# A change to a kernel

A Trainium2 kernel in raw Bass. Each change is traced through the code before it is run; then its result is given, and at the end why.

## The inputs

From the reference program:

~~~python
kernel_name = 'mk_decoder_preln_d4_seqx_r8_1fc3be'
~~~

The reference program's inputs, by name, type and shape:

~~~text
x: float32 [4, 256, 256]
ctx_1024: float32 [4, 256, 128]
fside_BxS2xS2_0: float32 [4, 256, 256]
fside_BxSx2_0: float32 [4, 256, 2]
L0_attn_norm_w: float32 [256]
L0_attn_in_proj_w: float32 [6448, 256]
L0_attn_conv_w: float32 [3072, 4]
L0_attn_conv_b: float32 [3072]
L0_attn_dt_bias: float32 [48]
L0_attn_A_log: float32 [48]
L0_attn_D_param: float32 [48]
L0_attn_inner_norm_w: float32 [3072]
L0_attn_out_proj_w: float32 [256, 3072]
L0_attn_conv_state: float32 [1, 3072, 3]
L0_attn_ssm_state: float32 [1, 48, 128, 64]
L0_xattn_Wq: float32 [128, 128]
L0_xattn_bq: float32 [128]
L0_xattn_Wk: float32 [128, 128]
L0_xattn_bk: float32 [128]
L0_ffn_gate_w: float32 [256, 64]
L0_ffn_gate_proj: float32 [64, 256, 96]
L0_ffn_up_proj: float32 [64, 256, 96]
L0_ffn_down_proj: float32 [64, 96, 256]
L1_attn_Wq: float32 [256, 256]
L1_attn_bq: float32 [256]
L1_attn_Wk: float32 [256, 256]
L1_attn_bk: float32 [256]
L1_attn_Wv: float32 [256, 256]
L1_attn_bv: float32 [256]
L1_attn_Wo: float32 [256, 256]
L1_attn_bo: float32 [256]
L1_xattn_in_proj_w: float32 [256, 128]
L1_xattn_conv_w: float32 [256, 4]
L1_xattn_conv_b: float32 [256]
L1_xattn_x_proj_w: float32 [40, 256]
L1_xattn_dt_proj_w: float32 [256, 8]
L1_xattn_dt_proj_b: float32 [256]
L1_xattn_A_log: float32 [256, 16]
L1_xattn_D: float32 [256]
L1_ffn_weight: float32 [256, 256]
L1_ffn_bias: float32 [256]
L2_attn_Wq: float32 [256, 256]
L2_attn_Wk: float32 [64, 256]
L2_attn_Wv: float32 [64, 256]
L2_attn_Wo: float32 [256, 256]
L2_ffn_w_r: float32 [256]
L2_ffn_b_r: float32 []
L2_ffn_w1: float32 [256, 1024]
L2_ffn_b1: float32 [1024]
L2_ffn_w2: float32 [1024, 256]
L2_ffn_b2: float32 [256]
L3_attn_W_in: float32 [8224, 256]
L3_attn_W_out: float32 [256, 2048]
L3_attn_gamma: float32 [2048]
L3_attn_beta: float32 [2048]
L3_attn_D: float32 [32, 64]
L3_xattn_Wq: float32 [256, 256]
L3_xattn_Wkv: float32 [128, 512]
L3_xattn_Wout: float32 [256, 256]
L3_xattn_bout: float32 [256]
L3_ffn_wg: float32 [256, 8]
L3_ffn_w1: float32 [8, 128, 256]
L3_ffn_w2: float32 [8, 256, 128]
~~~

## The kernel

This version passes the check below. Parts that the changes do not touch are left out, as marked.

~~~python
from contextlib import ExitStack
import numpy as np
import concourse.bass as bass
from concourse import mybir
F32 = mybir.dt.float32
BF16 = mybir.dt.bfloat16
ALU = mybir.AluOpType
ACT = mybir.ActivationFunctionType
AX = mybir.AxisListType.X
P = 128
B = 4
S = 256
# ... lines 13 to 27 left out
class Stage:
# ... lines 29 to 32 left out
    def sem(self, *names):
        new = [self.nc.alloc_semaphore(f"{self.name}_{n}", num=SEM_BASE + len(self.sems) + i)
               for i, n in enumerate(names)]
        self.sems += new
        return new if len(new) > 1 else new[0]
    def sbuf(self, name, shape, dtype=F32):
        return self.stack.enter_context(self.nc.sbuf_tensor(f"{self.name}_{name}", shape, dtype))
# ... lines 40 to 52 left out
    def link(instruction):
        count[0] += 1
        instruction.then_inc(sem, 1)
        engine.wait_ge(sem, count[0])
        return instruction
# ... lines 58 to 63 left out
def normalize(nc, g, loads=(), rms=False, early=None, ones_in=()):
    if not rms:
        return normalize_by_halves(nc, g, loads, early, ones_in)
    res, xn, xT = g["res"], g["xn"], g["xT"]
    with Stage(nc, f"ln{g['stage']}") as st:
# ... lines 69 to 75 left out
        v_chain, var_ready, a_chain, rstd_ready, xn_ready, transposed, copied, added = st.sem(
# ... lines 77 to 80 left out
        with st.block() as block:
# ... lines 82 to 130 left out
            def _(act):
                nc.scalar.preload_act_table_set(EXP_LN)
                for turn in range(1, 2 + rms):
                    for to in ones_in[:1] if turn == 1 else ones_in[1:]:
                        n, groups = to.shape[0], to.shape[1]
# ... lines 136 to 139 left out
                    nc.scalar.activation(rstd[:, :], logv[:, :], ACT.Exp, scale=-0.5).then_inc(rstd_ready, 1)
# ... lines 141 to 145 left out
            def _(pool):
                if rms:
                    for t in range(NT):
                        pool.wait_ge(xn_ready, t + 1)
                        nc.gpsimd.tensor_tensor(res[:, t, :], res[:, t, :], xn[:, t, :], ALU.add).then_inc(added, 1)
# ... lines 151 to 159 left out
def normalize_by_halves(nc, g, loads, early, ones_in):
    res, xn, xT = g["res"], g["xn"], g["xT"]
    H = NT // 2
    with Stage(nc, f"ln{g['stage']}") as st:
# ... lines 164 to 171 left out
        stats_done, moments, root, half_root, refine, rstd, shifted, xn_v, xn_a, transposed, w_in, var_ready, log_done = st.sem(
            "stats_done", "moments", "root", "half_root", "refine", "rstd", "shifted", "xn_v", "xn_a", "transposed",
            "w_in", "var_ready", "log_done")
        with st.block() as block:
# ... lines 176 to 184 left out
            def _(dve):
                def stat(t):
                    nc.vector.bn_stats(stats[:, t, :], res[:, t, :]).then_inc(stats_done, 1)
# ... lines 188 to 192 left out
                def guess(h):
# ... lines 194 to 255 left out
            def _(act):
                nc.scalar.preload_act_table_set(EXP_LN)
                for h in range(2):
                    at = slice(h * H, (h + 1) * H)
                    act.wait_ge(var_ready, h + 1)
                    nc.scalar.activation(logv[:, at], var[:, at], ACT.Ln).then_inc(log_done, 1)
                    act.wait_ge(log_done, h + 1)
                    nc.scalar.activation(y[:, 0, at], logv[:, at], ACT.Exp, scale=-0.5).then_inc(root, 1)
                for h in range(2):
                    act.wait_ge(rstd, h + 1)
                    act.wait_ge(shifted, h + 1)
                    for t in (h * H + 2, h * H + 3):
                        nc.scalar.activation(xn[:, t, :], res[:, t, :], ACT.Identity, bias=shift[:, t:t + 1],
                                             scale=y[:, 1, t:t + 1]).then_inc(xn_a, 1)
                act.wait_ge(transposed, 2)
                nc.scalar.copy(xT[:, :, 1, :], pt[:, 1, :, 0:S])
                act.wait_ge(transposed, B)
                nc.scalar.copy(xT[:, 1, B - 1, :], pt[:, B - 1, 1, 0:S])
            @block.tensor
            def _(pe):
                for b in range(B):
# ... lines 277 to 280 left out
                    for k in range(KT):
                        for t in range(ST):
                            last = nc.tensor.transpose(pt[:, b, k, t * P:(t + 1) * P],
                                                       xn[:, ST * b + t, k * P:(k + 1) * P], g["ident"][:, :])
# ... lines 285 to 287 left out
HQ = 16
# ... lines 289 to 291 left out
def mamba2(nc, g):
    I = g["in"]
    with Stage(nc, "l0w") as wst:
# ... lines 295 to 298 left out
        heads = wst.sbuf("heads", [L0_H, 2])
        pick = wst.sbuf("pick", [102, P], BF16)
        rowsL = wst.sbuf("rowsL", [102, 2, L0_HQ, S], BF16)
        rowsR = wst.sbuf("rowsR", [102, 2, L0_HQ, S], BF16)
        normalize(nc, g, [(heads[:, :], I["l0_heads"]), (w_in[:, :, :], I["l0_w_in"]), (chan[:, :, :], I["l0_chan"]),
                          (pick[:, :], I["l0_pick"])],
# ... lines 305 to 311 stand in the diff
    U = B * L0_J
    FIRST, END = -4, U + 8
    NROWS = 6
# ... lines 315 to 341 left out
    with Stage(nc, "l0") as st:
# ... lines 343 to 347 left out
        dec = st.sbuf("dec", [P, 2, 2, SC])
        ec = st.sbuf("ec", [P, 2, S])
        gg = st.sbuf("gg", [P, 2, SC])
# ... lines 351 to 355 left out
        m3 = st.sbuf("m3", [P, 2, SC])
# ... lines 357 to 362 left out
        dt, bT, hc = xn[0:L0_H, 0:6, :], xn[:, 6, :], xn[:, 7, :]
# ... lines 364 to 366 left out
        pd = st.psum("pd", [P, 2, 512])
        ph = st.psum("ph", [P, 512])
        py = st.psum("py", [P, 512])
        po = st.psum("po", [P, 512])
        (h0_in, w_out_in, rows, pool_chain, neg_exp, neg_done) = st.sem(
            "h0_in", "w_out_in", "rows", "pool_chain", "neg_exp", "neg_done")
        (x_proj, ident_done, edge_done, tap_done, th_done, xf_done, pt_written, pt_read, pd_done, ph_done,
         dec_done, ec_done, gg_done, hc_done, xd_done, py_done, y_done, sq_done, sum_done, z_done, thz_done,
         sz_done, yg_done, out_done, sg_done) = st.sem(
# ... lines 376 to 383 stand in the diff
            def _(sp):
                sp.dma_start(h0[:, :], I["l0_h0"]).then_inc(h0_in, 16)
                for b in range(B):
                    sp.wait_ge(split_done, b + 1)
                    if b >= 2:
                        sp.wait_ge(ph_done, (b - 1) * L0_J)
                    for i in range(3):
                        sp.dma_start(rowsR[i:i + 97:32, b % 2, :, :], cs[:, i, :]).then_inc(rows, 16)
                        sp.dma_start(rowsL[i + 3:i + 100:32, b % 2, :, :], cs[:, 3 + i, :]).then_inc(rows, 16)
# ... lines 393 to 398 left out
            def _(pe):
# ... lines 400 to 402 left out
                def project(out, c0, w, b):
                    for k in range(KT):
                        last = nc.tensor.matmul(out, w_in[:, k, c0:c0 + w], xT[:, k, b, :],
                                                start=(k == 0), stop=(k == KT - 1))
                    return last
                for n in range(FIRST, END):
# ... lines 409 to 413 left out
                    if has(u):
# ... lines 415 to 417 left out
                        for t in range(ST):
                            last = nc.tensor.transpose(pt[:, t * P:(t + 1) * P], xf[:, u % RX, t * P:(t + 1) * P],
                                                       ident[:, :])
                        last.then_inc(pt_written, 1)
# ... lines 422 to 428 stand in the diff
                        left, right = rowsL[:, b % 2, :, :], rowsR[:, b % 2, :, :]
# ... lines 430 to 445 stand in the diff
                                         start=True, stop=True).then_inc(ph_done, 1)
                    u = n - 3
                    if has(u):
                        b, j = divmod(u, L0_J)
                        pe.wait_ge(gg_done, u + 1)
                        if u >= 1:
                            pe.wait_ge(y_done, u)
                        for e in range(2):
                            half = slice(e * L0_HD, (e + 1) * L0_HD)
                            nc.tensor.matmul(py[half, 0:S], xtok[:, u % 2, 0, half], gg[:, e, 0:S],
                                             start=True, stop=False)
                        for e in range(2):
                            half = slice(e * L0_HD, (e + 1) * L0_HD)
                            last = nc.tensor.matmul(py[half, P:S], xtok[:, u % 2, 1, half], gg[:, e, S:SC],
# ... lines 460 to 465 left out
                    if has(u):
# ... lines 467 to 470 left out
                        if j == 0 and b >= 1:
                            pe.wait_ge(res_done, ST * b)
# ... lines 473 to 501 left out
            def _(act):
                nc.scalar.activation(neg_a[:, :], heads[:, 1:2], ACT.Exp).then_inc(neg_exp, 1)
                for n in range(FIRST, END):
# ... lines 505 to 510 left out
                    if has(n):
# ... lines 512 to 516 left out
                        nc.scalar.activation(acc[:, n % RA, :], px[:, 0:S], ACT.Identity,
                                             bias=chan[:, n % L0_J, 4:5], scale=chan[:, n % L0_J, 3:4]
# ... lines 519 to 526 left out
                    if has(u):
# ... lines 528 to 530 left out
                        nc.scalar.copy(xtok[:, u % 2, :, :], pt[:, 0:S].rearrange("p (t c) -> p t c", t=ST)
                                       ).then_inc(pt_read, 1)
                        act.wait_ge(pd_done, u + 1)
# ... lines 534 to 542 stand in the diff
                        act.wait_ge(y_done, u + 1)
                        if j == 0:
                            if b >= 2:
                                act.wait_ge(res_done, ST * (b - 1))
# ... lines 547 to 555 left out
                    if has(u):
# ... lines 557 to 559 left out
                        nc.scalar.activation(thz[:, u % 2, :], pz[:, 0:S], ACT.Tanh, scale=0.5).then_inc(thz_done, 1)
# ... lines 561 to 564 left out
                    if b is not None:
                        if 3 in ks:
                            if b >= 1:
                                act.wait_ge(split_done, b)
                            nc.scalar.activation(dt[:, 0, :], pt[0:L0_H, S:2 * S], ACT.Identity,
                                                 bias=heads[:, 0:1]).then_inc(pt_read, 1)
                        if 4 in ks:
                            act.wait_ge(pt_read, pt_at["element", n - 1] + 1)
                            nc.scalar.activation(dt[:, 1, :], dt[:, 0, :], ACT.Abs).then_inc(dt_act, 1)
                        if 5 in ks:
                            act.wait_ge(dt_act, 3 * b + 1)
                            nc.scalar.activation(dt[:, 2, :], dt[:, 1, :], ACT.Exp, scale=-1.0).then_inc(dt_act, 1)
# ... lines 577 to 582 left out
                        if 12 in ks:
                            if b >= 2:
                                act.wait_ge(gg_done, (b - 1) * L0_J)
                            nc.scalar.copy(m3[:, b % 2, 0:S], pt[:, S:2 * S]).then_inc(pt_read, 1)
                        if 14 in ks:
                            nc.scalar.copy(m3[:, b % 2, S:SC], pt[:, S:S + P]).then_inc(pt_read, 1)
                    if bn is not None and kn == 4:
                        nc.scalar.copy(small[:, 0, :], pt[:, S:S + ST]).then_inc(pt_read, 1)
                    if (b is not None and 6 in ks) or (bn is not None and kn == 6):
                        nc.scalar.preload_act_table_set(EXP_LN)
                        if b is not None:
                            act.wait_ge(dt_act, 3 * b + 2)
                            nc.scalar.activation(dt[:, 3, :], dt[:, 2, :], ACT.Ln, bias=1.0).then_inc(dt_act, 1)
                        if bn is not None:
                            act.wait_ge(ms_done, bn + 1)
                            nc.scalar.activation(small[:, 2, :], small[:, 1, :], ACT.Ln).then_inc(log_done, 1)
                            act.wait_ge(log_done, bn + 1)
                            nc.scalar.activation(small[:, 3, :], small[:, 2, :], ACT.Exp,
                                                 scale=-0.5).then_inc(guess, 1)
# ... lines 602 to 638 left out
            def _(dve):
                link = in_order(dve, v_chain)
                dt_steps = [0]
                def dt_link(instruction):
                    dt_steps[0] += 1
                    instruction.then_inc(dt_dve, 1)
# ... lines 645 to 650 left out
                for n in range(FIRST, END):
                    b, k = norm_step(n)
                    if b is not None and k == 7:
                        dve.wait_ge(guess, b + 1)
                        newton_rsqrt(nc, link, small[:, 3, :], small[:, 1, :], small[:, 4, :])
                        dve.wait_ge(out_done, (b + 1) * L0_J)
                        for t in range(ST):
                            nc.vector.scalar_tensor_tensor(
                                out=res4(res)[:, b, t, :], in0=po[:, t * D:(t + 1) * D], scalar=small[:, 3, t:t + 1],
                                in1=res4(res)[:, b, t, :], op0=ALU.mult, op1=ALU.add).then_inc(res_done, 1)
                    v = n - 3
                    if has(v):
                        bv, jv = divmod(v, L0_J)
                        dve.wait_ge(ec_done, v + 1)
# ... lines 665 to 672 stand in the diff
                                                m3[:, bv % 2, None, :].broadcast_to([P, 2, SC]),
                                                ALU.mult).then_inc(gg_done, 1)
                    if has(n):
                        dve.wait_ge(edge_done, n + 1)
                        tap(n, 0)
                    w = n - 4
                    if has(w):
                        dve.wait_ge(thz_done, w + 1)
# ... lines 681 to 711 left out
                    if b is not None and k == 5:
                        dve.wait_ge(pt_read, pt_at["element", n - 1] + 1)
                        nc.vector.tensor_scalar(small[:, 1, :], small[:, 0, :], 1.0 / L0_I, LN_EPS, ALU.mult,
                                                ALU.add).then_inc(ms_done, 1)
                    b, ks = dt_step(n)
                    for k in ks:
                        if k == 8:
                            dve.wait_ge(dt_act, 3 * b + 3)
# ... lines 720 to 723 left out
                        else:
                            dve.wait_ge(dt_dve, dt_steps[0])
# ... lines 726 to 745 left out
                        if k == 17:
                            nc.vector.tensor_scalar(cs[:, 5, :], cs[:, 2, :], -1.0, None,
                                                    ALU.mult).then_inc(split_done, 1)
def res4(res):
    return res[:, :, :].rearrange("p (b t) d -> p b t d", b=B)
def warm_up(nc, out, identb, maskT, n=WARM_UP):
    for _ in range(n):
        nc.tensor.matmul(out, identb[:, :], maskT[:, :], start=True, stop=True)
# ... lines 754 to 760 left out
    nc.vector.tensor_scalar(parts[4], parts[1], -1.0, None, ALU.mult)
    nc.vector.tensor_scalar(parts[5], parts[2], -1.0, None, ALU.mult).then_inc(done, 1)
# ... lines 763 to 779 stand in the diff
    with Stage(nc, "l0xw") as wst:
        w = wst.sbuf("w", [CTX, 2, CTX])
        bias = wst.sbuf("bias", [CTX, 2])
        normalize(nc, g, [(w[:, :, :], I["l0x_w"]), (bias[:, :], I["l0x_b"]), (g["ctxT"][:, :, :], I["ctxT"])])
        with Stage(nc, "l0x") as st:
# ... lines 785 to 792 left out
            proj, qk_done, energy, max_done, att_done, v_chain, scaled, transp, attT_done, mixed, added = st.sem(
                "proj", "qk_done", "energy", "max_done", "att_done", "v_chain", "scaled", "transp", "attT_done",
                "mixed", "added")
            with st.block() as block:
                @block.tensor
                def _(pe):
                    for b in range(B + 1):
# ... lines 800 to 813 left out
                        if b >= 1:
# ... lines 815 to 818 left out
                            for m in range(KT):
                                for n in range(KT):
                                    last = nc.tensor.transpose(pT[:, i % 2, n, m * P:(m + 1) * P],
                                                               att[:, i % 2, m, n * P:(n + 1) * P], g["ident"][:, :])
# ... lines 823 to 856 left out
                def _(dve):
                    link = in_order(dve, v_chain)
                    for b in range(B + 1):
# ... lines 860 to 868 left out
                        if b >= 1:
                            dve.wait_ge(mixed, b)
                            now = res4(res)[:, b - 1, :, :]
                            nc.vector.tensor_tensor(now, now, po[:, (b - 1) % 2, :, :], ALU.add).then_inc(added, 1)
MOE_E, MOE_F, MOE_N, MOE_RING = 64, 96, 48, 6
MOE_BIG = 2.0 ** 63
def mixture(nc, g):
    res, xT, I = g["res"], g["xT"], g["in"]
    TOK = B * S
    with Stage(nc, "moe") as wst:
# ... lines 879 to 886 left out
        with Stage(nc, "moee") as st:
# ... lines 888 to 924 left out
            logits, v_chain, shifted, prob_done, xb_done, zeroed = st.sem(
                "logits", "v_chain", "shifted", "prob_done", "xb_done", "zeroed")
            (cast, g_done, u_done, g_read, u_read, exp_done, one_plus, ln_done, inv_done, gated, h_done,
             o_done, o_act, o_dve, used, summed, rounded) = st.sem(
                "cast", "g_done", "u_done", "g_read", "u_read", "exp_done", "one_plus", "ln_done",
                "inv_done", "gated", "h_done", "o_done", "o_act", "o_dve", "used", "summed", "rounded")
            with st.block() as block:
# ... lines 932 to 939 left out
                def _(pool):
# ... lines 941 to 952 left out
                    for i in range(U):
                        pool.wait_ge(exp_done, i + 1)
# ... lines 955 to 994 left out
                def _(act):
                    for k in range(KT):
                        nc.scalar.copy(xb[:, k, :], xT[:, k, :, :].rearrange("p b s -> p (b s)")).then_inc(xb_done, 1)
                    act.wait_ge(shifted, 1)
                    nc.scalar.activation(prob[:, :, :], rest[:, :, :], ACT.Exp).then_inc(prob_done, 1)
                    for i in range(U + LAG):
                        if i < U:
# ... lines 1002 to 1007 left out
                            nc.scalar.activation(ex[:, i % 4, :], gb[:, i % 4, :], ACT.Exp,
                                                 scale=-1.0).then_inc(exp_done, 1)
# ... lines 1010 to 1017 left out
                        if 1 <= i <= U:
# ... lines 1019 to 1024 left out
                            nc.scalar.activation(ex[:, j % 4, :], lx[:, j % 2, :], ACT.Exp,
                                                 scale=-1.0).then_inc(inv_done, 1)
# ... lines 1027 to 1117 left out
def project_heads(nc, g, name, items, v, stacks, qparts, kparts, HD, carried, tables_of=()):
# ... lines 1119 to 1122 left out
    heads, hd = vaug.shape[2], vaug.shape[3] - 1
    with Stage(nc, name) as st:
# ... lines 1125 to 1132 left out
        proj, taken, qf_done, split_done, v_chain, v_proj, v_done = st.sem(
# ... lines 1134 to 1138 left out
        with st.block() as block:
# ... lines 1140 to 1164 left out
            def _(act):
                slots = [(stack, n) for n in range(stacks[0].shape[1]) for stack in stacks]
                for u in steps:
# ... lines 1168 to 1185 left out
                    if u < len(slots):
                        stack, n = slots[u]
                        flat = stack[:, n, :, :].rearrange("p h t -> p (h t)").bitcast(F32)
                        nc.scalar.activation(flat, g["ones"][:, 0:1].broadcast_to([P, flat.shape[1]]), ACT.Copy,
                                             scale=0.0).then_inc(cleared, 1)
# ... lines 1191 to 1201 left out
            def _(dve):
# ... lines 1203 to 1216 left out
                def rotate(u):
                    (w, ws, bias, tables, src, out), half = units[u]
                    width = w.shape[2]
                    now = qf[0:width, u % 2, :]
# ... lines 1221 to 1229 left out
                def split(u):
                    (w, ws, bias, tables, src, out), half = units[u]
                    width = w.shape[2]
                    now = qf[0:width, u % 2, :]
# ... lines 1234 to 1275 left out
def attend(nc, g, name, H, HD, NKV, causal, scale, qparts, kparts, stacks, vaug, w_out, b_out, carried):
    res, ident, identb = g["res"], g["ident"], g["identb"]
# ... lines 1278 to 1288 left out
    with Stage(nc, name) as st:
# ... lines 1290 to 1320 left out
        with st.block() as block:
# ... lines 1322 to 1373 left out
                            last = nc.tensor.matmul(pS[:, at % 2, k, q0:q0 + P], identb[:, :], g["maskT"][:, :],
                                                    start=False, stop=True)
# ... lines 1376 to 1437 left out
            def _(act):
                for i in STEPS:
                    at = i - LAG
                    if 0 <= at < N:
# ... lines 1442 to 1444 left out
                        if causal:
                            nc.scalar.activation(ex[:, at % XR, 0, :], pS[:, at % 2, 0, :], ACT.Exp, scale=scale)
                            nc.scalar.activation(ex[:, at % XR, 1, P:S], pS[:, at % 2, 1, P:S], ACT.Exp,
                                                 scale=scale).then_inc(exp_done, 1)
# ... lines 1449 to 1534 left out
    I, xT = g["in"], g["xT"]
# ... lines 1536 to 1552 left out
    I, xT = g["in"], g["xT"]
# ... lines 1554 to 1573 left out
    I, xT = g["in"], g["xT"]
# ... lines 1575 to 1610 left out
        link(nc.vector.scalar_tensor_tensor(out=out, in0=turns[:, :], scalar=-PI_A, in1=ang[:, :],
                                            op0=ALU.mult, op1=ALU.add))
# ... lines 1613 to 1621 left out
    res, xn, I = g["res"], g["xn"], g["in"]
# ... lines 1623 to 1631 left out
            exp_done = st.sem("exp_done")
# ... lines 1633 to 1855 left out
                            last = nc.tensor.matmul(py[:, n, :], g["ident"][:, :], hc[:, i % R, q, :],
                                                    start=(c == 0 and n == 0 and q == 0),
                                                    stop=(c == NCH - 1 and n == M1_ET - 1 and q == CH - 1))
# ... lines 1859 to 1862 left out
def ternary(nc, g):
    res, xT, I = g["res"], g["xT"], g["in"]
    with Stage(nc, "l1fw") as wst:
# ... lines 1866 to 1868 left out
        with Stage(nc, "l1f") as st:
# ... lines 1870 to 1875 left out
            v_chain, q_done, turned, qT_done, outp, added, summed = st.sem(
# ... lines 1877 to 1919 left out
def half_tokens(nc, g, ahead):
    res, xT, I = g["res"], g["xT"], g["in"]
    with Stage(nc, "l2fw") as wst:
# ... lines 1923 to 1928 left out
        before = wst.sbuf("before", [P, ST, S])
        normalize(nc, g, [(w_r[:, :, :], I["l2f_wr"]), (b_r[:, :], I["l2f_br"]), (before[:, :, :], I["before"]),
                          (w1[:, :, :], I["l2f_w1"]), (b1[:, :], I["l2f_b1"])])
        with Stage(nc, "l2f") as st:
# ... lines 1933 to 1966 left out
            with st.block() as block:
# ... lines 1968 to 1995 left out
                            nc.tensor.transpose(po[0:NT, 0, 0:P], score[:, :], g["ident"][:, :]).then_inc(turned, 1)
# ... lines 1997 to 2014 left out
                def _(act):
# ... lines 2016 to 2020 left out
                    for n in range(2):
                        act.wait_ge(angle, n + 1)
                        nc.scalar.activation(rope[:, n, :], rope[:, n, :], ACT.Sin,
                                             scale=1.0 if n == 0 else meta[:, 1:2]).then_inc(sine, 1)
                @block.vector
                def _(dve):
# ... lines 2027 to 2033 left out
                    for t in range(NT):
                        now = row[:, (t // ST) * S:(t // ST + 1) * S]
# ... lines 2036 to 2057 left out
def top_experts(nc, g):
    res, xT, I = g["res"], g["xT"], g["in"]
# ... lines 2060 to 2160 left out
def quant_experts(nc, g):
    res, xT, I, ctxT = g["res"], g["xT"], g["in"], g["ctxT"]
    ident, identb, ones = g["ident"], g["identb"], g["ones"]
    LAST = 2 * B - 1
    with Stage(nc, "l2xw") as wst:
        wgu = wst.sbuf("wgu", [P, KT, B, S])
        normalize(nc, g, [(wgu[:, :, :, :], I["l2x_gu"])])
        with Stage(nc, "l2x") as st:
# ... lines 2169 to 2209 left out
            with st.block() as block:
# ... lines 2211 to 2296 left out
                def _(act):
                    def root(n, m):
                        act.wait_ge(ratio, n + 1)
                        nc.scalar.activation(m[1], m[0], ACT.Ln).then_inc(log_done, 1)
                        act.wait_ge(log_done, n + 1)
                        nc.scalar.activation(m[2], m[1], ACT.Exp, scale=0.5).then_inc(guess, 1)
                    def scale(u, n):
                        for k in range(kts(u)):
                            last = nc.scalar.activation(sc[:, u, n, k, :], source(u, n, k), ACT.Copy,
                                                        scale=factor(u, n, k))
# ... lines 2307 to 2318 left out
                    def sigmoid(u):
                        act.wait_ge(h_done, u + 1)
                        nc.scalar.activation(sig[:, u, :, :], h[:, u, :, 0:EXP_I], ACT.Exp,
                                             scale=-1.0).then_inc(exp_done, 1)
                        act.wait_ge(exp_done, u + 1)
# ... lines 2324 to 2326 left out
                        nc.scalar.activation(sig[:, u, :, :], sig[:, u, :, :], ACT.Exp,
                                             scale=-1.0).then_inc(sig_done, 1)
# ... lines 2329 to 2498 left out
L3_G = L3_H // HQ
def half_tokens_then_mamba3(nc, g):
    with Stage(nc, "l3w") as wst:
# ... lines 2502 to 2510 left out
        rowsL = wst.sbuf("rowsL", [38, HQ, S], BF16)
        rowsR = wst.sbuf("rowsR", [38, HQ, S], BF16)
        g["stage"] = 9
        normalize(nc, g, early=(w_in_in, 16), ones_in=(rowsL, rowsR))
        m = {"w_in": w_in, "w_out": w_out, "chan": chan, "gw": gw, "sums": sums, "rowsL": rowsL, "rowsR": rowsR,
             "xin": wst.sbuf("xin", [P, KT, S]), "xtok": wst.sbuf("xtok", [P, ST, L3_I]),
             "yz": wst.sbuf("yz", [P, L3_J, S]),
             "squares": wst.sbuf("squares", [P, S])}
        mamba3_ends(nc, g, "l3s", m, None, 0)
        with nc.Fori(0, B - 1) as b:
            mamba3_heads(nc, g, "l3b", m)
            mamba3_ends(nc, g, "l3c", m, b, b + 1)
        mamba3_heads(nc, g, "l3h", m)
# ... lines 2524 to 2530 stand in the diff
    SC = S + P
    with Stage(nc, name) as st:
        bc = st.sbuf("bc", [P, 2, 2, S])
# ... lines 2534 to 2538 left out
        dec = st.sbuf("dec", [P, 2, 2, SC])
        gg = st.sbuf("gg", [P, 2, 2, SC])
# ... lines 2541 to 2543 left out
        pd = st.psum("pd", [P, 2, 512])
        py = st.psum("py", [P, 512])
        ptr = st.psum("ptr", [P, 512])
        (bc_proj, bc_done, z_done, sig_done, sz_done, xtr, xd_done, cb_done, diff_done, exp_done, g_done, y_done,
# ... lines 2548 to 2553 stand in the diff
                for j in range(L3_J + 1):
                    if j < L3_J:
# ... lines 2556 to 2559 left out
                                last = nc.tensor.matmul(pbc[:, n * S:(n + 1) * S],
                                                        w_in[:, k, c0 + j * P:c0 + (j + 1) * P], xin[:, k, :],
                                                        start=(k == 0), stop=(k == KT - 1))
# ... lines 2563 to 2570 stand in the diff
                            last = nc.tensor.matmul(pz[:, 0:S], w_in[:, k, ZC + j * P:ZC + (j + 1) * P],
                                                    xin[:, k, :], start=(k == 0), stop=(k == KT - 1))
                        last.then_inc(z_done, 1)
                        if j >= 1:
                            pe.wait_ge(xd_done, j)
                        for t in range(ST):
                            last = nc.tensor.transpose(ptr[:, t * P:(t + 1) * P], xtok[:, t, j * P:(j + 1) * P],
                                                       ident[:, :])
# ... lines 2579 to 2582 left out
                        for e in range(2):
# ... lines 2584 to 2586 left out
                            last = nc.tensor.matmul(pc[:, e, S:SC], bt[:, P:S], ct[:, P:S], start=True, stop=True)
                        last.then_inc(cb_done, 1)
                    if j >= 1:
# ... lines 2590 to 2593 left out
                        for e in range(2):
# ... lines 2595 to 2597 left out
                            nc.tensor.matmul(py[rows_, 0:S], xtok[:, 0, cols], gg[:, i % 2, e, 0:S],
                                             start=True, stop=False)
                            last = nc.tensor.matmul(py[rows_, P:S], xtok[:, 1, cols], gg[:, i % 2, e, S:SC],
# ... lines 2601 to 2603 left out
            def _(act):
                for j in range(L3_J):
                    act.wait_ge(bc_proj, j + 1)
                    if j >= 2:
# ... lines 2608 to 2614 stand in the diff
                    act.wait_ge(z_done, j + 1)
                    if j >= 2:
                        act.wait_ge(sz_done, j - 1)
                    nc.scalar.activation(sig[:, j % 2, :], pz[:, 0:S], ACT.Tanh,
                                         scale=0.5).then_inc(sig_done, 1)
# ... lines 2620 to 2622 left out
                    nc.scalar.activation(xd[:, j % 2, :], ptr[:, 0:S], ACT.Copy,
                                         scale=chan[:, j, 0:1]).then_inc(xd_done, 1)
# ... lines 2625 to 2628 left out
                    nc.gpsimd.tensor_tensor(yz[:, j, :], ys[:, j % 2, :], sz[:, j % 2, :],
                                            ALU.mult).then_inc(yz_done, 1)
            @block.vector
# ... lines 2632 to 2637 stand in the diff
                        nc.vector.scalar_tensor_tensor(out=sz[:, j % 2, :], in0=sig[:, j % 2, :], scalar=1.0,
                                                       in1=pz[:, 0:S], op0=ALU.add,
                                                       op1=ALU.mult).then_inc(sz_done, 1)
                        dve.wait_ge(exp_done, j + 1)
                        dve.wait_ge(cb_done, j + 1)
                        if j >= 2:
                            dve.wait_ge(y_done, j - 1)
                        nc.vector.tensor_tensor(gg[:, j % 2, :, :], dec[:, j % 2, :, :], pc[:, :, 0:SC],
                                                ALU.mult).then_inc(g_done, 1)
                    if 1 <= j <= L3_J:
# ... lines 2648 to 2653 left out
                    if j >= 2:
                        i = j - 2
                        dve.wait_ge(yz_done, i + 1)
                        if i == 0:
                            nc.vector.tensor_tensor(squares[:, :], yz[:, i, :], yz[:, i, :],
                                                    ALU.mult).then_inc(summed, 1)
                        else:
# ... lines 2661 to 2664 left out
                            nc.vector.tensor_tensor(squares[:, :], squares[:, :], sq[:, i % 2, :],
                                                    ALU.add).then_inc(summed, 1)
def mamba3_ends(nc, g, name, m, end, start):
    res, xT = g["res"], g["xT"]
    w_in, w_out, gw, rowsL, rowsR = m["w_in"], m["w_out"], m["gw"], m["rowsL"], m["rowsR"]
    xin, xtok, yz, squares = m["xin"], m["xtok"], m["yz"], m["squares"]
    XC, ZC, BC, CC, AC = L3_COLS
    NQ = L3_I // 512
    with Stage(nc, name) as st:
# ... lines 2674 to 2681 left out
        (x_in, a_proj, a_exp, v_chain, split_done, rows, proj, taken, used, var_ready, a_chain, guess, scaled,
         gw_ready) = st.sem(
            "x_in", "a_proj", "a_exp", "v_chain", "split_done", "rows", "proj", "taken", "used", "var_ready",
            "a_chain", "guess", "scaled", "gw_ready")
        with st.block() as block:
            @block.gpsimd
            def _(pool):
                if start is not None:
                    nc.gpsimd.tensor_copy(xin[:, :, :], xT[:, :, start, :]).then_inc(x_in, 1)
# ... lines 2691 to 2722 left out
            def _(act):
                if start is not None:
                    act.wait_ge(a_proj, 1)
                    nc.scalar.activation(al[:, 0, :], pa[0:L3_H, 0:S], ACT.Exp).then_inc(a_exp, 1)
                if end is not None:
# ... lines 2728 to 2730 left out
                    nc.scalar.activation(small[:, 5, :], small[:, 4, :], ACT.Exp, scale=-0.5).then_inc(guess, 1)
# ... lines 2732 to 2737 left out
            def _(dve):
                link = in_order(dve, v_chain)
                if start is not None:
# ... lines 2741 to 2743 left out
                    split_rows(nc, link, al[:, 1, :], al[:, 0, :], al[:, 2, :], [cs[:, n, :] for n in range(6)],
                               split_done)
                if end is not None:
# ... lines 2747 to 2752 left out
                    dve.wait_ge(guess, 1)
                    newton_rsqrt(nc, link, small[:, 5, :], small[:, 3, :], small[:, 6, :])
                    link(nc.vector.tensor_scalar(small[:, 7, :], small[:, 0, :], -1.0, None, ALU.mult))
                    for t in range(ST):
                        link(nc.vector.scalar_tensor_tensor(out=tmp[:, t, :], in0=gw[:, 0, :],
                                                            scalar=small[:, 7, t:t + 1], in1=po[:, t, 0:D],
                                                            op0=ALU.mult, op1=ALU.add))
                        link(nc.vector.scalar_tensor_tensor(out=tmp[:, t, :], in0=tmp[:, t, :],
                                                            scalar=small[:, 5, t:t + 1], in1=gw[:, 1, :],
                                                            op0=ALU.mult, op1=ALU.add))
                        nc.vector.tensor_tensor(res4(res)[:, end, t, :], res4(res)[:, end, t, :], tmp[:, t, :], ALU.add)
                if end is None:
                    dve.wait_ge(gw_ready, 1)
                    nc.vector.tensor_copy(gw[:, :, :], po[:, :, 0:D])
            @block.sync
            def _(sp):
                if start is not None:
                    sp.wait_ge(split_done, 1)
                    for q in range(L3_G):
                        for n in range(3):
                            at = 32 * q + n
                            of = slice(q, L3_H, L3_G)
                            sp.dma_start(rowsR[at:at + 1, :, :], cs[of, n, :]).then_inc(rows, 16)
                            sp.dma_start(rowsL[at + 3:at + 4, :, :], cs[of, 3 + n, :]).then_inc(rows, 16)
                    sp.wait_ge(rows, 16 * 6 * L3_G)
STAGES = {0: mamba2, 1: context_mix, 2: mixture, 3: causal_attention, 4: mamba1, 5: ternary, 6: rotary_attention,
          7: quant_experts, 8: half_tokens_then_mamba3, 10: positional_cross, 11: top_experts}
def lay_out(inputs):
# ... lines 2781 to 2786 left out
    def by_dim(heads, hd):
        n = min(P // hd, heads)
        at = np.arange(heads * hd).reshape(heads // n, n, hd)
# ... lines 2790 to 2802 left out
    o = {
        "x": np.ascontiguousarray(v["x"]),
        "ident": np.eye(P, dtype=np.float32),
        "identb": np.eye(P, dtype=np.float32).astype(bf16),
        "maskT": np.where(i[:, None] > i[None, :], NEG, 0.0).astype(bf16),
# ... lines 2808 to 2874 left out
def load_context(nc, g):
    with Stage(nc, "context") as st:
        loaded = st.sem("loaded")
# ... lines 2878 to 2882 left out
def build(nc, I, out, stages=range(12)):
    ctx = ExitStack()
    g = {"in": I}
    def sbuf(name, shape, dtype=F32):
        return ctx.enter_context(nc.sbuf_tensor(name, shape, dtype))
    with ctx:
# ... lines 2889 to 2891 left out
        g["parts"] = [nc.dram_tensor(f"parts_{n}", (3, D, B * S), BF16, kind="Internal").ap() for n in "qk"]
# ... lines 2893 to 2900 left out
        with Stage(nc, "start") as st:
            loaded = st.sem("loaded")
            with st.block() as block:
# ... lines 2904 to 2907 left out
                def _(sp):
                    sp.dma_start(res[:, :, :], I["x"].rearrange("b (t p) d -> p (b t) d", p=P)).then_inc(loaded, 16)
                    sp.dma_start(g["ident"][:, :], I["ident"]).then_inc(loaded, 16)
                    sp.dma_start(g["identb"][:, :], I["identb"]).then_inc(loaded, 16)
                    sp.dma_start(g["maskT"][:, :], I["maskT"]).then_inc(loaded, 16)
# ... lines 2913 to 2922 left out
        with Stage(nc, "end") as st:
            stored = st.sem("stored")
            with st.block() as block:
                @block.sync
                def _(sp):
                    sp.dma_start(out.rearrange("b (t p) d -> p (b t) d", p=P), res[:, :, :]).then_inc(stored, 16)
                    sp.wait_ge(stored, 16)
def kernel(**inputs):
# ... lines 2931 to 2934 left out
    I = {name: nc.dram_tensor(f"in_{name}", a.shape, mybir.dt.from_np(a.dtype), kind="ExternalInput").ap()
# ... lines 2936 to 2940 left out
~~~

## The check

Each version is built for the chip and then run in the instruction-level simulator with its race detector on. The run must end, and the outputs must be finite and agree with the reference within bounds. A version can fail by a data race, a semaphore race, a deadlock, NaN or inf, wrong values, a read of memory that it has not written, or a refusal by the build. The simulator fills memory that was never written with NaN and refuses most reads of bytes that still belong to an earlier tile. The race detector takes semaphore waits and drains, with what follows from them, as order. Queue order serves between TensorE's matmuls and transposes, except in the row-tile case below; on another engine it does not order a compute instruction's write after an earlier compute instruction's read, whatever the distance. It also counts as data races, when nothing orders them, two engines on one PSUM bank and 32-partition quadrant, reads included; two matmuls from different row tiles of one tiling mode into one bank and quadrant; and two Pool instructions in which different Q7 cores both read or both write the same 16 partitions, the cores being counted from each operand's start partition. A wait on an engine's compute instruction covers its earlier compute instructions. Most reads of SBUF or PSUM bytes last written under another tensor's name are refused, padding included.

## Change 1, to the kernel above

~~~diff
--- before.py
+++ after.py
@@ -305,7 +305,7 @@
                   rms=True, ones_in=[rows[:, slot, :, :] for slot in range(2) for rows in (rowsL, rowsR)])
         mamba2_stream(nc, g, w_in, w_out, h0, chan, heads, pick, rowsL, rowsR)
 def mamba2_stream(nc, g, w_in, w_out, h0, chan, heads, pick, rowsL, rowsR):
-    res, xT, xn, ident, identb, maskT = g["res"], g["xT"], g["xn"], g["ident"], g["identb"], g["maskT"]
+    res, xT, xn, ident, maskT = g["res"], g["xT"], g["xn"], g["ident"], g["maskT"]
     I = g["in"]
     SC = S + P
     XC, BC, CC, DT = L0_I, 2 * L0_I, 2 * L0_I + L0_N, 2 * L0_I + 2 * L0_N
@@ -376,8 +376,8 @@
             "x_proj", "ident_done", "edge_done", "tap_done", "th_done", "xf_done", "pt_written", "pt_read", "pd_done",
             "ph_done", "dec_done", "ec_done", "gg_done", "hc_done", "xd_done", "py_done", "y_done", "sq_done",
             "sum_done", "z_done", "thz_done", "sz_done", "yg_done", "out_done", "sg_done")
-        (dt_act, dt_dve, split_done, ms_done, log_done, guess, v_chain, res_done) = st.sem(
-            "dt_act", "dt_dve", "split_done", "ms_done", "log_done", "guess", "v_chain", "res_done")
+        (dt_act, dt_dve, split_done, ms_done, log_done, guess, v_chain, res_done, clipped) = st.sem(
+            "dt_act", "dt_dve", "split_done", "ms_done", "log_done", "guess", "v_chain", "res_done", "clipped")
         EDGE = 7
         with st.block() as block:
             @block.sync
@@ -422,7 +422,7 @@
                         if j == 0:
                             pe.wait_ge(rows, 16 * NROWS * (b + 1))
                         if u >= 1:
-                            pe.wait_ge(dec_done, u)
+                            pe.wait_ge(clipped, u)
                             pe.wait_ge(ec_done, u)
                             pe.wait_ge(hc_done, u)
                         heads2 = (2 * j, 2 * j + 1)
@@ -430,16 +430,12 @@
                         pairs = [(pd[:, e, :], row3(left, h, L0_G, 6), row3(right, h, L0_G, 6))
                                  for e, h in enumerate(heads2)]
                         for out, lhs, rhs in pairs:
-                            nc.tensor.matmul(out[:, 0:S], lhs[:, 0:P], rhs, start=True, stop=False)
+                            nc.tensor.matmul(out[:, 0:S], lhs[:, 0:P], rhs, start=True, stop=True)
                         for out, lhs, rhs in pairs:
-                            nc.tensor.matmul(out[:, S:SC], lhs[:, P:S], rhs[:, P:S], start=False, stop=False)
+                            last = nc.tensor.matmul(out[:, S:SC], lhs[:, P:S], rhs[:, P:S], start=True, stop=True)
+                        last.then_inc(pd_done, 1)
                         two = slice(64 * (j % 2), 64 * (j % 2) + 35)
                         nc.tensor.matmul(ph[:, 0:S], pick[two, :], right[two, j // 2, :], start=True, stop=True)
-                        for out, lhs, rhs in pairs:
-                            last = nc.tensor.matmul(out[:, 0:SC].rearrange("p (n c) -> p n c", c=P)[:, 0:3:2, :],
-                                                    identb[:, :], maskT[:, None, :].broadcast_to([P, 2, P]),
-                                                    start=False, stop=True)
-                        last.then_inc(pd_done, 1)
                         if u == 0:
                             pe.wait_ge(h0_in, 16)
                         nc.tensor.matmul(ph[:, S:2 * S], h0[:, j * P:(j + 1) * P], cT[:, b % 2, :],
@@ -534,9 +530,13 @@
                         if u >= 2:
                             act.wait_ge(gg_done, u - 1)
                             act.wait_ge(hc_done, u - 1)
-                        nc.scalar.activation(dec[:, u % 2, :, :], pd[:, :, 0:SC], ACT.Exp).then_inc(dec_done, 1)
+                        nc.scalar.activation(dec[:, u % 2, :, :], pd[:, :, 0:SC], ACT.Relu, scale=-1.0
+                                             ).then_inc(clipped, 1)
                         act.wait_ge(ph_done, u + 1)
                         nc.scalar.activation(ec[:, u % 2, :], ph[:, 0:S], ACT.Exp).then_inc(ec_done, 1)
+                        act.wait_ge(clipped, u + 1)
+                        nc.scalar.activation(dec[:, u % 2, :, :], dec[:, u % 2, :, :], ACT.Exp, scale=-1.0
+                                             ).then_inc(dec_done, 1)
                     u = n - 4
                     if has(u):
                         b, j = divmod(u, L0_J)
@@ -665,8 +665,13 @@
                         if v >= 1:
                             dve.wait_ge(xd_done, v)
                         nc.vector.tensor_tensor(hc[:, :], ec[:, v % 2, :], ph[:, S:2 * S], ALU.mult).then_inc(hc_done, 1)
+                        dve.wait_ge(dec_done, v + 1)
                         if jv == 0:
                             dve.wait_ge(pt_read, m3_ready(bv))
+                            now = m3[:, bv % 2, :].rearrange("p (n c) -> p n c", c=P)[:, 0:3:2, :]
+                            link(nc.vector.scalar_tensor_tensor(
+                                out=now, in0=maskT[:, None, :].broadcast_to([P, 2, P]), scalar=-1.0, in1=now,
+                                op0=ALU.is_ge, op1=ALU.mult))
                         if v >= 1:
                             dve.wait_ge(py_done, v)
                         nc.vector.tensor_tensor(gg[:, :, :], dec[:, v % 2, :, :],
@@ -763,17 +768,12 @@
 def row3(rows, h, groups, n=3):
     at = 32 * (h % groups)
     return rows[at:at + n, h // groups, :]
-def log_decays(nc, outs, rowsL, rowsR, heads, groups, identb, maskT, last_rows=()):
+def log_decays(nc, outs, rowsL, rowsR, heads, groups):
     pairs = [(out, row3(rowsL, h, groups, 6), row3(rowsR, h, groups, 6)) for out, h in zip(outs, heads)]
     for out, left, right in pairs:
-        nc.tensor.matmul(out[:, 0:S], left[:, 0:P], right, start=True, stop=False)
+        nc.tensor.matmul(out[:, 0:S], left[:, 0:P], right, start=True, stop=True)
     for out, left, right in pairs:
-        nc.tensor.matmul(out[:, S:S + P], left[:, P:S], right[:, P:S], start=False, stop=False)
-    for out, lhs, rhs in last_rows:
-        nc.tensor.matmul(out, lhs, rhs, start=True, stop=True)
-    for out, left, right in pairs:
-        last = nc.tensor.matmul(out.rearrange("p (n c) -> p n c", c=P)[:, 0:3:2, :], identb[:, :],
-                                maskT[:, None, :].broadcast_to([P, 2, P]), start=False, stop=True)
+        last = nc.tensor.matmul(out[:, S:S + P], left[:, P:S], right[:, P:S], start=True, stop=True)
     return last
 def context_mix(nc, g):
     res, xT, I = g["res"], g["xT"], g["in"]
@@ -2524,7 +2524,7 @@
         mamba3_ends(nc, g, "l3e", m, B - 1, None)
 L3_COLS = [n * L3_I for n in range(5)]
 def mamba3_heads(nc, g, name, m):
-    ident, identb, maskT = g["ident"], g["identb"], g["maskT"]
+    ident, maskT = g["ident"], g["maskT"]
     w_in, chan, rowsL, rowsR = m["w_in"], m["chan"], m["rowsL"], m["rowsR"]
     xin, xtok, yz, squares = m["xin"], m["xtok"], m["yz"], m["squares"]
     XC, ZC, BC, CC, AC = L3_COLS
@@ -2548,6 +2548,7 @@
          ys_done, yz_done, sq_done, summed) = st.sem(
             "bc_proj", "bc_done", "z_done", "sig_done", "sz_done", "xtr", "xd_done", "cb_done", "diff_done",
             "exp_done", "g_done", "y_done", "ys_done", "yz_done", "sq_done", "summed")
+        masked = st.sem("masked")
         with st.block() as block:
             @block.tensor
             def _(pe):
@@ -2563,8 +2564,8 @@
                         last.then_inc(bc_proj, 1)
                         if j >= 1:
                             pe.wait_ge(exp_done, j)
-                        log_decays(nc, [pd[:, e, 0:SC] for e in range(2)], rowsL, rowsR, (2 * j, 2 * j + 1), L3_G,
-                                   identb, maskT).then_inc(diff_done, 1)
+                        log_decays(nc, [pd[:, e, 0:SC] for e in range(2)], rowsL, rowsR, (2 * j, 2 * j + 1),
+                                   L3_G).then_inc(diff_done, 1)
                         if j >= 1:
                             pe.wait_ge(sz_done, j)
                         for k in range(KT):
@@ -2608,7 +2609,7 @@
                         act.wait_ge(cb_done, j - 1)
                     nc.scalar.copy(bc[:, j % 2, :, :], pbc[:, :].rearrange("p (n t) -> p n t", n=2)
                                    ).then_inc(bc_done, 1)
-                    act.wait_ge(diff_done, j + 1)
+                    act.wait_ge(masked, 2 * j + 2)
                     if j >= 2:
                         act.wait_ge(g_done, j - 1)
                     nc.scalar.activation(dec[:, j % 2, :, :], pd[:, :, 0:SC], ACT.Exp).then_inc(exp_done, 1)
@@ -2632,6 +2633,11 @@
             def _(dve):
                 for j in range(L3_J + 2):
                     if j < L3_J:
+                        dve.wait_ge(diff_done, j + 1)
+                        for e in range(2):
+                            now = pd[:, e, 0:SC].rearrange("p (n c) -> p n c", c=P)[:, 0:3:2, :]
+                            nc.vector.tensor_tensor(now, now, maskT[:, None, :].broadcast_to([P, 2, P]),
+                                                    ALU.min).then_inc(masked, 1)
                         dve.wait_ge(sig_done, j + 1)
                         if j >= 2:
                             dve.wait_ge(yz_done, j - 1)
~~~

### Trace

1. The hunks, in order.
   - `mamba2_stream` unpack: drops `identb`, keeps `maskT`.
   - `st.sem`: adds `clipped`.
   - PE: the wait for `pd` reuse becomes `clipped >= u`. The four log-decay matmuls each get `start=True, stop=True`. The two mask matmuls go. `pd_done` moves to the second `out[:, S:SC]` matmul.
   - ACT: `dec` slot u%2 is written by `Relu(-pd)` (inc `clipped`), then rewritten in place by `Exp(-dec)` after `ec` (inc `dec_done`).
   - DVE: new wait `dec_done >= v + 1`. At `jv == 0`, the diagonal blocks of `m3[:, bv % 2]` are masked in place.
   - `log_decays`: same start/stop change, mask matmuls and `last_rows` removed, shorter signature.
   - `mamba3_heads`: `identb` dropped, new semaphore `masked`. ACT waits for `masked >= 2*j + 2`. DVE waits for `diff_done`, then takes the minimum of two blocks of each `pd` bank with `maskT` in place.

2. Names. `identb` leaves both unpacks. The printed uses in these two functions are the removed mask matmuls and the changed `log_decays` call. Some PE lines (400 to 402) and others are left out. `warm_up` takes `identb` as an argument, and no call of it is printed, so nothing is concluded from it. `link` exists in the mamba2 DVE block (`link = in_order(dve, v_chain)`), and its count lives in a closure, so one more call moves all later waits consistently. `st.sem("masked")` returns a single semaphore through `new[0]`.

3. PSUM bits in `pd`. `pd` is [P, 2, 512] fp32, one 2 KiB bank per e. `out[:, 0:S]` starts with `start=True`; then `out[:, S:SC]` also has `start=True` in the same bank. Does the second erase columns 0 to 255? The Trainium skill's PSUM page says that the first-matmul flag clears has_written bits over the bank and quadrants and leaves the data. The first group is one matmul and never adds again, so its cleared bits are not consulted. The values in 0:384 are the raw log decays.

4. Row tiles. `row3` takes six rows from partition 32*(h % groups). Heads 2j and 2j+1 use different row tiles, but write banks e=0 and e=1. Within one bank both matmuls of a step use the same row tile. From u=0 to u=1 the row tile may change (with four groups, 0 to 64 for e=0), but PE first waits for `clipped >= 1`, set by the ACT read that itself waited for `pd_done >= 1`. Row tiles in one bank are ordered. The `pick` matmul now directly precedes the `h0` matmul in bank `ph`. `pick[two]` has 35 rows, a 64-row tile, and `h0` contracts with `cT`. Is this one tiling mode? `bT = xn[:, 6, :]` and `hc = xn[:, 7, :]` span 128 partitions, so the state size fills the array and the modes differ. The two were also on the queue together before, with no semaphore between them.

5. `pd_done`. It is now on the last matmul of pair e=1. Matmuls complete in program order, and a wait covers earlier PE instructions, so all four writes are covered. `ph_done` still comes later, and its waiter on the sync engine, which overwrites `rowsL`/`rowsR`, still follows all their reads.

6. ACT in mamba2. u=0: wait for `pd_done >= 1`, Relu into `dec[:, 0]`, `clipped`=1. Wait for `ph_done >= 1`, Exp into `ec[:, 0]`, `ec_done`=1. Wait for `clipped >= 1`, Exp in place, `dec_done`=1. The ACT read after write therefore has a semaphore. u=2: `gg_done >= 1` precedes the Relu, so DVE has finished reading `dec[:, 0]` of u=0. The last u works the same with counts U. Relu with scale -1 gives max(-x, 0), and Exp with scale -1 gives exp(min(x, 0)). Is Relu in the active table? The Trainium skill's ScalarE page says cheap functions such as relu are in every set. `dec` and `pd` are fp32, and ACT may read two PSUM banks here, as the old Exp did with the same operand.

7. Who relied on `dec_done` preceding `ec_done`? DVE formerly got `dec` through `ec_done >= v + 1`. Now `ec_done` comes first, which would leave `gg` reading the Relu result. The diff adds `dve.wait_ge(dec_done, v + 1)` before the `gg` multiply. That closes it. PE needs only the end of the `pd` read, which `clipped >= u` gives. `ph` is still guarded by `ec_done` and `hc_done`. `hc` reads `ph` on DVE after `ec_done`; the ACT instruction that follows works in SBUF, so there is no shared bank.

8. Deadlock in mamba2. PE for step u waits on `clipped`, `ec_done`, `hc_done`, all of step u-1. ACT between `ec` and the second Exp waits only on its own earlier Relu. DVE waits for `dec_done` after issuing `hc`, so PE is released without it. At u=0 there are no such PE waits. No cycle arises.

9. Masking `m3`. SC=384 gives n=3 blocks of 128; `[:, 0:3:2, :]` picks 0 and 2, the same blocks the old mask matmuls hit. `(maskT is_ge -1.0) * m3`: `maskT` is 0 where kept and NEG where row > column, so the factor is 1 or 0, provided NEG lies below -1, which a usable additive exp mask needs. Rows are source tokens in `pd` (`lhs[:, 0:P]` gives output partitions) and identity times `maskT` had that orientation, so the triangle agrees. Block 1 is wholly causal. Above the diagonal, x may be positive, yet exp(min(x,0)) is at most 1 and is multiplied by 0. No infinity arises. Operands are SBUF, start at partition 0, and shapes are [P, 2, P].

10. Order around `m3`. ACT writes 0:S at step 12 and S:SC at step 14; DVE waits for `pt_read >= m3_ready(bv)`. Its body is left out, but the passing `gg` read all 384 columns after that wait. The in-place write is followed by `link`'s increment and wait, before `gg` reads. Is it applied twice? Only at `jv == 0`, once per b. Reuse by b=2: ACT waits for `gg_done >= L0_J`, every read for b=0, which also covers the earlier mask write. The step 14 write follows that wait in ACT's order.

11. mamba3 operands. `tensor_tensor(now, now, maskT..., ALU.min)` has one PSUM input, one bf16 SBUF input and an fp32 PSUM output, which VectorE may write. It runs on bank e while PE has finished (`diff_done >= j + 1`). ACT enters only at `masked >= 2*j + 2`: j=0 needs 2, j=1 needs 4, and each j adds 2. PE rewrites `pd` only after `exp_done >= j`. So no two engines meet in a bank. Kept entries give min(x, 0), with x at most 0 up to rounding; masked ones give at most NEG, whose exp is 0 as before. Middle block 1 is not touched.

12. Deadlock in mamba3. j=0: PE gives `diff_done`=1, DVE gives `masked`=2, ACT gives `exp_done`=1, then `sig`. j=1: DVE waits for `diff_done >= 2`; PE needs `exp_done >= 1`, already produced by ACT in j=0, and must finish its j=0 pass, whose cb work and z matmuls do not need DVE's j=1. PE's later wait `sz_done >= 1` is met in DVE's j=0 pass. Middle j: `g_done >= j - 1` is met by DVE pass j-2; py work of j-1 follows `diff_done` in PE's pass j, and DVE reads y for it after the mask. At j = L3_J, DVE skips the block. Some PE lines are left out; no printed wait closes a cycle. Could `masked` carry counts into the next `Fori` trip? It joins `self.sems` like its siblings, and gets the same treatment.

13. Forecast. No fault follows from the printed lines. The riskiest access is the `gg` read of `dec` after the two-step rewrite, closed by `dve.wait_ge(dec_done, v + 1)`; next is the in-place `pd` minimum, closed by `masked >= 2*j + 2`. The remaining risk is in left-out uses of `identb`. The version should pass.

Verdict before the run: it passes the check (chance of passing: 84 in 100).

### Result

The version passed the check. It also gave the right result on a Trainium2 chip.

## Why change 1 passed

A near version produced NaN or inf:

~~~text
NonfiniteError: dt.float32@l0_pd_set:[[1024, 128], [512, 2], [1, 384]]_acted has 3210 nonfinite elements, 3.265380859375%
~~~

From that version to this one (the hunks that bear on the fault; 5 others are left out):

~~~diff
--- before.py
+++ after.py
@@ -531,7 +531,11 @@
                             act.wait_ge(gg_done, u - 1)
                             act.wait_ge(hc_done, u - 1)
-                        nc.scalar.activation(dec[:, u % 2, :, :], pd[:, :, 0:SC], ACT.Exp).then_inc(dec_done, 1)
+                        nc.scalar.activation(dec[:, u % 2, :, :], pd[:, :, 0:SC], ACT.Relu, scale=-1.0
+                                             ).then_inc(clipped, 1)
                         act.wait_ge(ph_done, u + 1)
                         nc.scalar.activation(ec[:, u % 2, :], ph[:, 0:S], ACT.Exp).then_inc(ec_done, 1)
+                        act.wait_ge(clipped, u + 1)
+                        nc.scalar.activation(dec[:, u % 2, :, :], dec[:, u % 2, :, :], ACT.Exp, scale=-1.0
+                                             ).then_inc(dec_done, 1)
                     u = n - 4
                     if has(u):
@@ -662,4 +666,5 @@
                             dve.wait_ge(xd_done, v)
                         nc.vector.tensor_tensor(hc[:, :], ec[:, v % 2, :], ph[:, S:2 * S], ALU.mult).then_inc(hc_done, 1)
+                        dve.wait_ge(dec_done, v + 1)
                         if jv == 0:
                             dve.wait_ge(pt_read, m3_ready(bv))
@@ -670,7 +675,7 @@
                         if v >= 1:
                             dve.wait_ge(py_done, v)
-                        nc.vector.scalar_tensor_tensor(out=gg[:, :, :], in0=dec[:, v % 2, :, :], scalar=1.0,
-                                                       in1=m3[:, bv % 2, None, :].broadcast_to([P, 2, SC]),
-                                                       op0=ALU.min, op1=ALU.mult).then_inc(gg_done, 1)
+                        nc.vector.tensor_tensor(gg[:, :, :], dec[:, v % 2, :, :],
+                                                m3[:, bv % 2, None, :].broadcast_to([P, 2, SC]),
+                                                ALU.mult).then_inc(gg_done, 1)
                     if has(n):
                         dve.wait_ge(edge_done, n + 1)
@@ -2605,5 +2610,5 @@
                     nc.scalar.copy(bc[:, j % 2, :, :], pbc[:, :].rearrange("p (n t) -> p n t", n=2)
                                    ).then_inc(bc_done, 1)
-                    act.wait_ge(diff_done, j + 1)
+                    act.wait_ge(masked, 2 * j + 2)
                     if j >= 2:
                         act.wait_ge(g_done, j - 1)
@@ -2629,10 +2634,9 @@
                 for j in range(L3_J + 2):
                     if j < L3_J:
-                        dve.wait_ge(exp_done, j + 1)
+                        dve.wait_ge(diff_done, j + 1)
                         for e in range(2):
-                            now = dec[:, j % 2, e, :].rearrange("p (n c) -> p n c", c=P)[:, 0:3:2, :]
-                            nc.vector.scalar_tensor_tensor(
-                                out=now, in0=now, scalar=1.0, in1=past[:, None, :].broadcast_to([P, 2, P]),
-                                op0=ALU.min, op1=ALU.mult).then_inc(masked, 1)
+                            now = pd[:, e, 0:SC].rearrange("p (n c) -> p n c", c=P)[:, 0:3:2, :]
+                            nc.vector.tensor_tensor(now, now, maskT[:, None, :].broadcast_to([P, 2, P]),
+                                                    ALU.min).then_inc(masked, 1)
                         dve.wait_ge(sig_done, j + 1)
                         if j >= 2:
@@ -2641,5 +2645,5 @@
                                                        in1=pz[:, 0:S], op0=ALU.add,
                                                        op1=ALU.mult).then_inc(sz_done, 1)
-                        dve.wait_ge(masked, 2 * j + 2)
+                        dve.wait_ge(exp_done, j + 1)
                         dve.wait_ge(cb_done, j + 1)
                         if j >= 2:
~~~

The version holds because no exponential sees a large positive log decay. With the mask matmuls gone, `pd` where row > column (below the diagonal, the part that `maskT` masks) holds raw differences, which can be positive and large.

In `mamba2_stream`, `ACT.Relu, scale=-1.0` gives max(-x, 0), and `ACT.Exp, scale=-1.0` then gives exp(min(x, 0)), at most 1. The 0/1 factor folded into `m3` removes the masked part. `act.wait_ge(clipped, u + 1)` orders the two ACT steps, and `dve.wait_ge(dec_done, v + 1)` keeps `gg` off the Relu result. In `mamba3_heads`, the `ALU.min` with `maskT` runs on `pd` before Exp, held by `masked >= 2 * j + 2`.

The near version applied Exp to raw `pd` and took `op0=ALU.min` with 1.0 afterwards, in the `gg` instruction. The message names `l0_pd` over [128, 2, 384], "acted", with 3210 nonfinite elements: 3210 of 98304 is 3.265%. The activation's own result was refused, so the later minimum could not save it. Its `mamba3_heads` had the same order, but the run stopped in `l0`; whether that stage overflows is not run. The deciding rule, that a nonfinite value on the way fails, comes from the check and the message; the overflow follows from the code.

The trace in hindsight. The forecast was right. Step 9 decided it: "x may be positive, yet exp(min(x,0)) is at most 1" is what the near version lacks, and steps 6 and 11 give the clamp before each Exp. Step 13 instead ranked the `gg` read order as riskiest; that wait is also needed. Step 9 has one false phrase: the positive entries lie below the diagonal, not "Above the diagonal", since `maskT` is NEG where row > column, as the same step says earlier; its bound holds for every entry, so the conclusion stands. Step 4 infers the `h0` contraction size from `xn` views, since the shapes of `h0` and `cT` are left out, and leans on the earlier queue. Steps 2 and 12 rest on left-out PE lines, and step 10 on `m3_ready`. The pass settles in the simulator the doubts about remaining `identb` uses, a hidden cycle, and `masked` across `Fori` trips; the chip run gave the right result.

To carry over. When an additive mask before an exponential becomes a multiplicative one after it, check that the exponential's input is still bounded above; a minimum applied after Exp comes too late for a check that refuses nonfinite intermediates.
